# A change to a kernel

A Trainium2 kernel in raw Bass. Each change is traced through the code before it is run; then its result is given, and at the end why.

## The inputs

From the reference program:

~~~python
kernel_name = 'mk_seq_postln_d1_jaxref_r8_6c5482'
~~~

The reference program's inputs, by name, type and shape:

~~~text
L0_attn_x: float32 [32, 256, 128]
L0_attn_W_attn: float32 [384, 128]
L0_attn_W_proj: float32 [128, 128]
L0_attn_lora_attn_A: float32 [128, 64]
L0_attn_lora_attn_B: float32 [64, 384]
L0_attn_lora_proj_A: float32 [128, 64]
L0_attn_lora_proj_B: float32 [64, 128]
L0_attn_bn_gamma: float32 [384]
L0_attn_bn_beta: float32 [384]
L0_ffn_router_ln_scale: float32 [128]
L0_ffn_router_ln_bias: float32 [128]
L0_ffn_router_w: float32 [8, 128]
L0_ffn_router_b: float32 [8]
L0_ffn_expert_ln_scale: float32 [8, 128]
L0_ffn_expert_ln_bias: float32 [8, 128]
L0_ffn_w1: float32 [8, 512, 128]
L0_ffn_b1: float32 [8, 512]
L0_ffn_w2: float32 [8, 128, 512]
L0_ffn_b2: float32 [8, 128]
~~~

## The kernel

This version passes the check below. Parts that the changes do not touch are left out, as marked.

~~~python
import math
from contextlib import ExitStack
import concourse.bass as bass
from concourse import mybir
F32 = mybir.dt.float32
BF16 = mybir.dt.bfloat16
F16 = mybir.dt.float16
I32 = mybir.dt.int32
U32 = mybir.dt.uint32
ALU = mybir.AluOpType
ACT = mybir.ActivationFunctionType
AXX = mybir.AxisListType.X
P = 128
# ... lines 14 to 16 left out
EPS_FFN = 1e-6
class Progress:
    def __init__(self, eng, sem):
        self.eng, self.sem, self.base, self.n = eng, sem, 0, 0
    def did(self, ins):
        ins.then_inc(self.sem, 1)
        self.n += 1
    def settle(self, at=None):
        self.eng.wait_ge(self.sem, self.base + (self.n if at is None else at))
def wait(eng, sem, value):
    if isinstance(value, int) and value <= 0:
        return
    eng.wait_ge(sem, value)
def run_steps(eng, step, total, unroll, front, back, progress=None, per_loop=0):
# ... lines 31 to 33 left out
    if loops:
        start = progress.n if progress else 0
        with eng.Fori(0, loops) as i:
            if progress:
                progress.base = eng.snap(i * per_loop)
# ... lines 39 to 42 left out
        if progress:
            progress.base, progress.n = 0, start + loops * per_loop
    for k in range(front + loops * unroll, total):
        step(k, k % unroll, k // unroll, k)
def build(nc, x, x_t, wide, low, r_b, w1_t, b1_rows, w2_t, b2, out):
    NB, T, C = x.shape
    _, E, H = w1_t.shape
    R = low.shape[0]
    HC = H // P
    NTOK = NB * T
    NT = NTOK // P
    TPB = T // P
    CAP = NTOK + P
    DUMMY = E * CAP
    NB0 = 18
    NTILE0 = NB0 * TPB - (E - 1)
    N1 = NT + E - 1
# ... lines 60 to 62 left out
    NPART = PARTS[1]
# ... lines 64 to 68 left out
    VW = E + P
    W2 = 2 * P + 3
    G2, SQ0, TOK2 = 2 * P, 2 * P + 1, 2 * P + 2
    TRASH = DUMMY + E * P
    queue1 = nc.dram_tensor("queue1", [DUMMY + E * P, W1], F32, kind="Internal").ap()
    queue2 = nc.dram_tensor("queue2", [TRASH + 2 * E * P, W2], F32, kind="Internal").ap()
    with ExitStack() as ctx:
        def sb(name, shape, dt=F32):
            return ctx.enter_context(nc.sbuf_tensor(name, shape, dt))
        def sem(name):
            return ctx.enter_context(nc.semaphore(name))
        bank = [ctx.enter_context(nc.psum_tensor(f"bank{i}", [P, 512], F32)) for i in range(8)]
        xT = sb("xT", [P, NTOK])
        x_all = sb("x_all", [P, NT, XW])
# ... lines 83 to 85 left out
        oh_all = sb("oh_all", [P, NT, 2, E], F16)
        x_int = x_all[:].bitcast(I32)
# ... lines 88 to 103 left out
        before = sb("before", [P, P], F16)
        not_before = sb("not_before", [P, P], F16)
        ones_h = sb("ones_h", [P, P], F16)
        ones = sb("ones", [P, P])
# ... lines 108 to 114 left out
        s_const, s_b1f, s_wr = sem("s_const"), sem("s_b1f"), sem("s_wr")
        s_small, s_go = sem("s_small"), sem("s_go")
        s_dve, s_pool = sem("s_dve"), sem("s_pool")
        CH = 4
        NCH = NT // CH
        pad_rows = sb("pad_rows", [P, E, W1])
        pad2_rows = sb("pad2_rows", [P, E, W2])
        s_x = [sem(f"s_x{c}") for c in range(NCH)]
        XT_B = 4
        s_xt = [sem(f"s_xt{c}") for c in range(NB // XT_B)]
        s_one, s_gram, s_warm = sem("s_one"), sem("s_gram"), sem("s_warm")
# ... lines 126 to 134 left out
        waT, wp, wpT, rwT, lsT, ldT = take(3 * P), take(P), take(P), take(E), take(E), take(E)
# ... lines 136 to 139 left out
        rb = sb("rb", [1, E])
        idle = sb("idle", [P, 6, P])
        wmT = idle[:, 0:3, :].rearrange("p a c -> p (a c)")
        wn = sb("wn", [P, 3, P])
        cov = sb("cov", [P, P + 1])
        scr3 = idle[:, 3:6, :]
# ... lines 146 to 151 stand in the diff
        wpmT = sb("wpmT", [P, P])
        wp2 = sb("wp2", [P, P])
        wp2T = sb("wp2T", [P, VW])
        tv_bc = sb("tv_bc", [P, P])
        MT = sb("MT", [P, P])
        u_z = sb("u_z", [P, 1])
# ... lines 158 to 161 left out
        rls_bc, rlb_bc = sb("rls_bc", [P, P]), sb("rlb_bc", [P, P])
        r_bias = sb("r_bias", [P, E])
# ... lines 164 to 175 left out
        s_w1 = [sem(f"s_w1_{n}") for n in range(-(-E // 3))]
        s_w2, s_wt, s_wc, s_dl, s_fl, s_b1s = [sem(n) for n in ("s_w2", "s_wt", "s_wc", "s_dl", "s_fl", "s_b1s")]
        U = 4
# ... lines 179 to 188 left out
        mx8 = sb("mx8", [P, TPB, 8])
        ix8 = sb("ix8", [P, TPB, 8], U32)
        base_h = sb("base_h", [P, TPB * 2, E], F16)
        ohr = sb("ohr", [P, TPB, 2, E])
        (s_z, s_v, s_zs, s_vs, s_sc, s_mx, s_p, s_pt, s_pts, s_y, s_oh, s_rk, s_pos, s_mv6, s_ln, s_rr, s_ge,
         s_yr) = [sem(n) for n in (
# ... lines 195 to 205 stand in the diff
        start = sb("start", [P, 2, 2, NPART])
        look = sb("look", [P, 2, 2, 2, NPART])
        g_iota = sb("g_iota", [P, NPART])
        j_iota = sb("j_iota", [P, 2])
        cmp = sb("cmp", [P, 2, 2, NPART])
        part_j = sb("part_j", [P, 2, 2])
        pick = sb("pick", [P, 2, 2, NPART])
        picked = sb("picked", [P, 2, 2, 2, NPART])
        tab_w = sb("tab_w", [P, 2, 2, 2, 32])
        tab_p = tab_w[:, :, :, :, 0]
        tab = sb("tab", [P, N1], I32)
# ... lines 217 to 223 left out
        ends_i = sb("ends_i", [1, 2 * E], I32)
        gd = sb("gd", [P, NT])
        e_col = sb("e_col", [P, TPB])
        s_n0, s_tot, s_tabp, s_tabt, s_tab, s_pad, s_zero, s_n0t = [sem(n) for n in (
            "s_n0", "s_tot", "s_tabp", "s_tabt", "s_tab", "s_pad", "s_zero", "s_n0t")]
        s_rows, s_pad2 = [sem(n) for n in ("s_rows", "s_pad2")]
        PROLOGUE = 3
        LIST_AT, LIST_STEPS, TAKE_AT = 8, 12, 22
# ... lines 232 to 237 stand in the diff
        XR, WR = 16, 4
        xg = sb("xg", [P, XR, W2])
        xg_int = xg[:].bitcast(I32)
        xgT = late([P, 2, P])
        w1c = late([P, WR, H])
        hs = late([P, 2, HC, P])
        orow = late([P, XR, W2])
        orow_int = orow.bitcast(I32)
# ... lines 246 to 249 left out
        neg_half = sb("neg_half", [P, 3])
        eps_0, eps_1 = sb("eps_0", [P, 1]), sb("eps_1", [P, 1])
        s_xg = [sem(f"s_xg{i}") for i in range(XR)]
        s_yo = [sem(f"s_yo{i}") for i in range(XR)]
        s_xn, s_gm, s_ac = sem("s_xn"), sem("s_gm"), sem("s_ac")
        s_ve, s_pw, s_on = sem("s_ve"), sem("s_pw"), sem("s_on")
        s_gt, s_gts, s_w1s, s_h, s_hs, s_yy, s_ys = [sem(n) for n in (
            "s_gt", "s_gts", "s_w1s", "s_h", "s_hs", "s_yy", "s_ys")]
        BY_SP, BY_ACT = 3, 3
        s_w1d = [sem(f"s_w1d{i}") for i in range(BY_SP)]
        ln_z = sb("ln_z", [P, 4])
        s_ra = sem("s_ra")
        s_own_pool = sem("s_own_pool")
        def own_wait(eng, s_own):
            eng.sem_inc(s_own, 1)
        zero_col = sb("zero_col", [P, 1])
        def x_row(b, t):
            return x_all[:, b * TPB + t, DATA:DATA + P]
        def x_cols(b, t, first, end):
            return x_all[:, b * TPB + t, first:end]
# ... lines 270 to 273 left out
        def _(sp):
            def load_chunk(c):
                sp.dma_start(x_all[:, c * CH:(c + 1) * CH, DATA:DATA + P], x_chunks[c]).then_inc(s_x[c], 16)
# ... lines 277 to 293 left out
            def pad(e, second):
                n = E + e if second else e
                end = sp.value_load(ends_i[0:1, n:n + 1], min_val=e * CAP, max_val=e * CAP + NTOK)
# ... lines 297 to 309 left out
            sp.wait_ge(s_scat[0], SCAT * NB0)
# ... lines 311 to 323 left out
            sp.wait_ge(s_scat[1], SCAT * (NB - NB0))
# ... lines 325 to 339 left out
        def _(pool):
# ... lines 341 to 343 left out
            pg.did(pool.memset(ones[:], 1.0))
            pg.did(pool.memset(ones_b[:], 1.0))
            pg.did(pool.memset(ones_h[:], 1.0))
            pg.did(pool.memset(cv3[:], 0.0))
            pg.did(pool.iota(base_h[:], [[0, TPB * 2], [CAP // P, E]], base=0, channel_multiplier=0,
                             allow_small_or_imprecise_dtypes=True))
            pg.did(pool.memset(own[:], 0.0))
            pg.did(pool.memset(one_col[:], 1.0))
            pg.did(pool.memset(zero_col[:], 0.0))
            pg.did(pool.memset(mask[:], 0.0))
            pg.did(pool.iota(iota_e[:], [[1, E]], base=0, channel_multiplier=0, allow_small_or_imprecise_dtypes=True))
            pg.did(pool.iota(g_iota[:], [[1, NPART]], base=1, channel_multiplier=0,
# ... lines 356 to 366 stand in the diff
            pg.did(pool.memset(tab_w[:], 0.0))
            pg.did(pool.iota(x_int[:, :, TOK], [[P, NT]], base=0, channel_multiplier=1))
# ... lines 369 to 374 stand in the diff
                pg.did(pool.iota(base[:, 0, c, 0:E], [[CAP, E]], base=0, channel_multiplier=0,
                                 allow_small_or_imprecise_dtypes=True))
            pg.settle()
            pg.did(pool.affine_select(out=ident[:], in_=ones[:], pattern=[[-1, P]], compare_op=ALU.is_equal,
                                      fill=0.0, base=0, channel_multiplier=1))
            pg.did(pool.affine_select(out=mask[:, 0:P], in_=mask[:, 0:P], pattern=[[-1, P]], compare_op=ALU.is_ge,
                                      fill=MASKED, base=0, channel_multiplier=1))
            for n in range(3):
                pg.did(pool.affine_select(out=own[:], in_=own[:], pattern=[[-1, E]], compare_op=ALU.not_equal,
                                          fill=1.0 / C, base=-32 * n, channel_multiplier=1))
                pg.settle()
            pg.did(pool.affine_select(out=before[:], in_=ones_h[:], pattern=[[1, P]], compare_op=ALU.is_gt,
                                      fill=0.0, base=0, channel_multiplier=-1))
            pg.did(pool.affine_select(out=not_before[:], in_=ones_h[:], pattern=[[-1, P]], compare_op=ALU.is_ge,
                                      fill=0.0, base=0, channel_multiplier=1))
            pg.settle()
            pool.sem_inc(s_const, 1)
            def number_pads(first):
                pg.did(pool.iota(pad_rows[:].bitcast(I32)[:, :, POS2 - DATA:POS2 - DATA + 1], [[P, E], [0, 1]],
                                 base=TRASH + first, channel_multiplier=1))
                pg.did(pool.iota(pad2_rows[:].bitcast(I32)[:, :, TOK2:TOK2 + 1], [[P, E], [0, 1]],
                                 base=NTOK + first, channel_multiplier=1))
                pg.settle()
            pg.did(pool.memset(pad_rows[:], 0.0))
            pg.did(pool.memset(pad2_rows[:], 0.0))
            pg.settle()
            pg.did(pool.memset(pad_rows[:, :, ROOT0 - DATA:ROOT0 - DATA + 1], 1.0))
# ... lines 402 to 409 stand in the diff
                pool.sem_inc(s_pad2, 1)
            def part_transfers():
                pg.settle()
                pg.did(pool.memset(idle[:, 0:3, :], 0.0))
            def gate(b):
                here = of_batch(b)
                pool.wait_ge(s_oh, b + 1)
                pg.did(pool.tensor_tensor(x_all[:, here, GE], e_col[:], gd[:, here], ALU.pow))
            def scatter(b):
# ... lines 419 to 423 left out
                for t in range(TPB):
                    part_transfers()
                    own_wait(pool, s_own_pool)
                    pool.indirect_dma_start(
                        out=queue1, out_offset=bass.IndirectOffsetOnAxis(x_int[:, b * TPB + t, POS1:POS1 + 1], 0),
                        in_=x_all[:, b * TPB + t, DATA:DATA + W1], in_offset=None).then_inc(s_scat[b >= NB0], 16)
            carried = {}
            def carry(j):
# ... lines 432 to 434 left out
                pg.did(pool.tensor_tensor(orow[:, slot, SQ0:SQ0 + 1], sd, sd, ALU.mult))
# ... lines 436 to 447 left out
            def root(j):
                pool.wait_ge(s_ve, j - N1 + 1)
                at = slice(j % 4, j % 4 + 1)
                pool.tensor_tensor(r_z[:, at], ve_z[:, at], neg_half[:, 0:1], ALU.pow).then_inc(s_pw, 1)
# ... lines 452 to 463 left out
            for b in range(NB):
                scatter(b)
                if b == NB0:
# ... lines 467 to 480 left out
        s_fold_pe, s_fold_dve = sem("s_fold_pe"), sem("s_fold_dve")
        @block.tensor
        def _(pe):
            mm, tr = pe.matmul, pe.transpose
            gram = bank[7][:, 0:P + 1]
            pe.wait_ge(s_warm, 1)
            for n in range(N_WARM):
                mm(bank[6][:, 0:P], warm[:], warm[:], start=True, stop=True)
            def fold_round(r):
                wait(pe, s_fold_dve, r)
                if r == 0:
                    pe.wait_ge(s_small, 16 * N_SMALL)
                    for a in range(3):
                        mm(bank[4][:, a * P:(a + 1) * P], aB[:, a * P:(a + 1) * P], aAT, start=True, stop=True)
                    last = mm(bank[2][:, 0:P], pB, pAT, start=True, stop=True)
                else:
                    pe.wait_ge(s_const, 1)
# ... lines 498 to 509 stand in the diff
                    pe.wait_ge(s_fl, 1)
                    pe.wait_ge(s_b1s, 1)
                wait(pe, s_wc, e if e > W1_FIRST else e - W1_FIRST + 1)
                mm(fold_bank(e)[:], fold_l[:, e, :], w1r[:, e], start=True, stop=False)
                mm(fold_bank(e)[:], pick_b[:, e, :], b1s[:], start=False, stop=True).then_inc(s_wt, 1)
            for c in range(NCH):
                pe.wait_ge(s_x[c], 16)
                if c == 0:
                    pe.wait_ge(s_one, 1)
                for t in range(CH):
                    r = c * CH + t
                    last = mm(gram, x_all[:, r, DATA:DATA + P], x_all[:, r, DATA:DATA + P + 1], start=(r == 0),
                              stop=(r == NT - 1))
# ... lines 523 to 528 stand in the diff
                          stop=True)
            last.then_inc(s_proj, 1)
            mm(bank[2][:, 3 * P + 2 * E:3 * P + 3 * E], wp2[:], wvvT[:, 0:E], start=True, stop=True).then_inc(s_wr, 1)
            for e in range(W1_FIRST):
                fold_w1(e)
            pe.wait_ge(s_qk, 1)
            mm(bank[2][:, 0:P], wn[:, 0, :], wn[:, 1, :], start=True, stop=True)
            mm(bank[2][:, P:P + 1], wn[:, 1, :], t01[:], start=True, stop=True).then_inc(s_m, 1)
            pe.wait_ge(s_qk, 2)
            mm(bank[3][:, 0:VW], wn[:, 2, :], wp2T[:], start=True, stop=True)
            mm(bank[3][:, VW:2 * VW], tv_bc[:], wp2T[:], start=True, stop=True).then_inc(s_vw, 1)
            tally = bank[7][:, 0:TPB * 2 * E]
            def add(weights, first, last, columns):
                return mm(columns, weights[:], oh_all[:, first:last + 1].rearrange("p t k e -> p (t k e)"),
                          start=False, stop=False, skip_group_check=True)
            mm(tally, ones_h[:], base_h[:].rearrange("p t e -> p (t e)"), start=True, stop=False,
               skip_group_check=True)
            def count_batch(b):
                add(not_before, b * TPB, b * TPB + 1, tally)
                return add(ones_h, b * TPB + 1, b * TPB + 1, tally[:, 0:2 * E])
            def make_z(b):
# ... lines 550 to 552 left out
                mm(bank[0][:, 0:T], MT[:], xT[:, b * T:(b + 1) * T], start=True, stop=True).then_inc(s_z, 1)
            def start_v(b):
                wait(pe, s_vs, b)
                mm(bank[1][:, 0:TPB * (E + VW)], ones_b[:], cv3[:], start=True, stop=False)
            def make_v(b):
                for t in range(TPB):
                    last = mm(bank[1][:, t * (E + VW):(t + 1) * (E + VW)], xT[:, b * T + t * P:b * T + (t + 1) * P],
                              wvvT[:], start=False, stop=(t == TPB - 1))
                last.then_inc(s_v, 1)
            def scores(b, s):
# ... lines 563 to 566 left out
                mm(sc[:, 0:P], zT[:, s, 0:P], x0, start=True, stop=True)
                mm(sc[:, P:2 * P], zT[:, s, P:T], x1, start=True, stop=True)
                mm(sc[:, 2 * P:3 * P], zT[:, s, P:T], x0, start=True, stop=True).then_inc(s_sc, 1)
            def turn_p(b):
# ... lines 571 to 575 left out
                for n in range(3):
                    last = tr(bank[4][:, n * P:(n + 1) * P], pr[:, s, n, :], ident[:])
                last.then_inc(s_pt, 1)
            def attend(b):
# ... lines 580 to 584 left out
                mm(bank[5][:, 0:VW], prT[:, s, 0, :], v0, start=True, stop=True)
                mm(bank[5][:, VW:2 * VW], prT[:, s, 2, :], v0, start=True, stop=False)
                mm(bank[5][:, VW:2 * VW], prT[:, s, 1, :], v1, start=False, stop=True).then_inc(s_y, 1)
            def rank(b):
# ... lines 589 to 591 left out
                if b:
                    add(not_before, here - TPB, here - 1, tally)
                    add(ones_h, here - 1, here, tally)
                else:
                    add(ones_h, here, here, tally[:, 2 * E:4 * E])
                add(before, here, here + 1, tally).then_inc(s_rk, 1)
# ... lines 598 to 626 left out
            def attend_step(k, q, use, known):
# ... lines 628 to 635 left out
                if has[1]:
                    turn_p(k - 1)
                if has[-1]:
                    make_v(ahead)
                    scores(ahead, ahead % 2)
                if has[1]:
# ... lines 642 to 651 stand in the diff
                pe.wait_ge(s_tabp, g + 1)
                mm(bank[6][:, 0:P], tab_w[:, g].rearrange("p c k n -> p (c k n)"), ident[:], start=True,
                   stop=True).then_inc(s_tabt, 1)
            first_steps()
            for k in range(PROLOGUE, NB):
                attend_step(k, k % U, k // U, k)
            def ffn_step(k, q, use, known):
                if known is None or known >= 2:
                    e = pe.value_load(tab_e(k - 2), min_val=0, max_val=E - 1)
                if known is None or known < NTILE:
# ... lines 662 to 668 left out
                if known is None or 0 <= known - 1 < NTILE:
# ... lines 670 to 676 left out
                    for h in range(HC):
                        last = mm(bank[2 + s][:, h * P:(h + 1) * P], w1c[:, (q - 1) % WR, h * P:(h + 1) * P],
                                  xgT[:, s, :], start=True, stop=True)
                    last.then_inc(s_h, 1)
                if known in PE_STEP_AT_TILE:
                    step = PE_STEP_AT_TILE[known]
                    attend_step(step, step % U, 0, step)
                if known is None or 0 <= known - 2 < NTILE:
# ... lines 685 to 689 left out
                    if known == 3:
                        pe.wait_ge(s_yr, NB)
                    for h in range(HC):
                        last = mm(bank[4 + s][:, 0:P], hs[:, s, h, :],
                                  w2T[:, bass.ds(e, 1), h, :].rearrange("p a d -> p (a d)"),
                                  start=(h == 0), stop=(h == HC - 1))
                    last.then_inc(s_yy, 1)
                if known == 7:
                    pe.wait_ge(s_pos, NB)
                    count_batch(NB - 1).then_inc(s_tot, 1)
                if known == TAKE_AT - 2:
                    spread_table(1)
                if known is not None and known + 1 == NTILE0:
# ... lines 703 to 712 left out
            def keep_warm(n):
                for _ in range(n):
                    mm(bank[6][:, 0:P], warm[:], warm[:], start=True, stop=True)
            last_steps()
            pe.wait_ge(s_tab, 1)
            keep_warm(8)
            pe.wait_ge(s_w2, 16 * E)
            for k in range(2, NTILE + 2):
                ffn_step(k, k % (2 * WR), k // (2 * WR), k)
        @block.scalar
# ... lines 723 to 732 stand in the diff
            act.wait_ge(s_dl, 1)
            for e in range(E):
                last = act.activation(fold_l[:, e, :], ident[:], ACT.Identity, bias=dl[:, e:e + 1],
                                      scale=lsT[:, e:e + 1])
            last.then_inc(s_fl, 1)
# ... lines 738 to 743 stand in the diff
            def copy_z(b):
                act.wait_ge(s_z, b + 1)
                wait(act, s_sc, b - 1)
                cp(zT[:, b % 2, :], bank[0][:, 0:T], bias=u_z[:]).then_inc(s_zs, 1)
            def copy_v(b):
                act.wait_ge(s_v, b + 1)
# ... lines 750 to 753 left out
            def roots(b, gated=None):
# ... lines 755 to 757 left out
                act.activation(lnv[:, s, :, 1], var, ACT.Ln, bias=eps_0[:])
                act.activation(lnv[:, s, :, 0], var, ACT.Ln, bias=eps_1[:],
                               scale=1.0 + EPS_FFN).then_inc(s_ln, 1)
# ... lines 761 to 763 left out
                act.activation(x_all[:, of_batch(b), ROOT:ROOT0 + 1], lnv[:, s], ACT.Exp, scale=-0.5).then_inc(s_rr, 1)
# ... lines 765 to 768 left out
            def exponentials(b):
# ... lines 770 to 773 left out
                act.activation(pr[:, s, 0, :], masked[:, s, 0:P], ACT.Exp, bias=nmax[:, s, 0:1], scale=-1.0,
                               accum_out=rsum[:, b % U, 0:1])
                act.activation(pr[:, s, 1:3, :].rearrange("p t c -> p (t c)"), masked[:, s, P:3 * P], ACT.Exp,
                               bias=nmax[:, s, 1:2], scale=-1.0, accum_out=rsum[:, b % U, 1:2]).then_inc(s_p, 1)
# ... lines 778 to 811 left out
            def gate(b):
                act.wait_ge(s_oh, b + 1)
                act.activation(x_all[:, of_batch(b), GE], gd[:, of_batch(b)], ACT.Exp).then_inc(s_ge, 1)
# ... lines 815 to 819 left out
            def fetch_w1(k, q):
                e = act.value_load(tab_e(k), min_val=0, max_val=E - 1)
                wait(act, s_h, k - WR + 1)
                cp(w1c[:, q % WR, :], w1T[:, bass.ds(e, 1), :].rearrange("p a h -> p (a h)"),
                   bias=zero_col[:]).then_inc(s_w1s, 1)
            def copy_turned(k, q):
                act.wait_ge(s_gt, k + 1)
                wait(act, s_h, k - 1)
                cp(xgT[:, q % 2, :], bank[q % 2][:, 0:P], bias=one_col[:]).then_inc(s_gts, 1)
# ... lines 829 to 837 left out
            def ffn_step(k, q, use, known):
# ... lines 839 to 842 left out
                if known is None or 0 <= known - 1 < NTILE:
# ... lines 844 to 848 left out
            act.preload_act_table_set("gelu_and_others")
            def root(j):
# ... lines 851 to 853 left out
                act.activation(ln_z[:, at], ve_z[:, at], ACT.Ln, bias=zero_col[:]).then_inc(s_ln, 1)
                act.wait_ge(s_ln, NB + n + 1)
                act.activation(r_z[:, at], ln_z[:, at], ACT.Exp, scale=-0.5).then_inc(s_ra, 1)
# ... lines 857 to 861 left out
            act.preload_act_table_set("natural_log_exp_and_others")
# ... lines 863 to 865 left out
        def _(v):
            pg = Progress(v, s_dve)
            def op(ins):
                pg.did(ins)
            v.wait_ge(s_const, 1)
            def fold_round(r):
                v.wait_ge(s_fold_pe, r + 1)
                if r == 0:
                    op(v.tensor_tensor(wmT.rearrange("c (i a) -> c a i", a=3),
                                       bank[4][:, 0:3 * P].rearrange("c (a i) -> c a i", a=3),
                                       waT.rearrange("c (i a) -> c a i", a=3), ALU.add))
                    op(v.tensor_tensor(wpmT[:], bank[2][:, 0:P], wpT, ALU.add))
                else:
                    op(v.tensor_copy(wp2T[:, E:VW], bank[2][:, P:2 * P]))
                    op(v.tensor_copy(wp2[:], bank[2][:, 2 * P:3 * P]))
# ... lines 881 to 887 stand in the diff
            op(v.tensor_tensor(dl[:], ldT, lsT, ALU.subtract))
            op(v.tensor_scalar(rls_bc[:], ones[:], rls, 1.0 / C, ALU.mult, ALU.mult))
            op(v.tensor_scalar(rlb_bc[:], ones[:], rlb, None, ALU.mult))
            pg.settle()
            op(v.tensor_scalar(dl[:], dl[:], 1.0 / C, None, ALU.mult))
            pg.settle()
            v.sem_inc(s_dl, 1)
            op(v.tensor_copy(pick_b[:], own[:].unsqueeze(2).to_broadcast([P, E, P])))
# ... lines 896 to 900 left out
            op(v.tensor_tensor(b1f[:], b1f[:], b1p[:], ALU.subtract))
# ... lines 902 to 906 left out
            op(v.tensor_tensor(b1f[:], b1f[:], b1p[:], ALU.subtract))
# ... lines 908 to 912 left out
            v.tensor_scalar(cov[:], bank[7][:, 0:P + 1], 1.0 / NTOK, None, ALU.mult).then_inc(s_cov, 1)
            v.wait_ge(s_proj, 1)
            pj = bank[3][:, 0:3 * (P + 1)].rearrange("p (g c) -> p g c", g=3)
            for g in range(3):
                op(v.tensor_tensor_reduce(scr3[:, g, :], pj[:, g, 0:P], wn[:, g, :], 1.0, EPS_BN, ALU.mult, ALU.add,
                                          bn[:, MSQ, g:g + 1]))
            op(v.tensor_copy(bn[:, MEAN_Y, :], pj[:, :, P]))
            pg.settle()
            op(v.tensor_tensor(bn[:, SQ, :], bn[:, MEAN_Y, :], bn[:, MEAN_Y, :], ALU.mult))
            pg.settle()
# ... lines 923 to 928 stand in the diff
            op(v.scalar_tensor_tensor(out=s01[:], in0=bn[:, SCALE, 0:1], scalar=float(C) ** -0.5, in1=bn[:, SCALE, 1:2],
                                      op0=ALU.mult, op1=ALU.mult))
            op(v.tensor_tensor(bn[:, SQ, :], bn[:, MEAN_Y, :], bn[:, SCALE, :], ALU.mult))
            pg.settle()
            op(v.tensor_scalar(wn[:, 0, :], wn[:, 0, :], s01[:], None, ALU.mult))
            op(v.tensor_tensor(bn[:, SHIFT, :], gb[:, 1, :], bn[:, SQ, :], ALU.subtract))
            pg.settle()
            op(v.scalar_tensor_tensor(out=t01[:], in0=bn[:, SHIFT, 0:1], scalar=float(C) ** -0.5, in1=bn[:, SCALE, 1:2],
                                      op0=ALU.mult, op1=ALU.mult))
            pg.settle()
            v.sem_inc(s_qk, 1)
            op(v.tensor_scalar(wn[:, 2, :], wn[:, 2, :], bn[:, SCALE, 2:3], None, ALU.mult))
            op(v.tensor_scalar(tv_bc[:], ones[:], bn[:, SHIFT, 2:3], None, ALU.mult))
# ... lines 942 to 953 left out
            def split_constant(n):
                op(v.tensor_copy(cvp[:, n, :], cv[:]))
                pg.settle()
                op(v.tensor_copy(cv3[32 * n:32 * n + 1, :].rearrange("p (t c) -> p t c", t=TPB)[:, :, E:E + VW],
                                 cvp[32 * n:32 * n + 1, n, :].unsqueeze(1).to_broadcast([1, TPB, VW])))
                if n < 2:
                    op(v.tensor_tensor(cv[:], cv[:], cvp[:, n, :], ALU.subtract))
                pg.settle()
            split_constant(0)
            rkb = bank[7][:, 0:TPB * 2 * E].rearrange("p (t k e) -> p t k e", k=2, e=E)
            def one_hots(b):
                return oh_all[:, of_batch(b), :, :]
            def row_max(b):
# ... lines 967 to 969 left out
                v.tensor_tensor_reduce(masked[:, s, 0:P], bank[2 + s][:, 0:P], mask[:, 0:P], -1.0, -MASKED, ALU.add,
                                       ALU.min, nmax[:, s, 0:1])
                v.tensor_tensor_reduce(masked[:, s, P:3 * P], bank[2 + s][:, P:3 * P], mask[:], -1.0, -MASKED, ALU.add,
# ... lines 973 to 976 left out
            def residual(b):
                v.wait_ge(s_y, b + 1)
                pg.settle()
                for t in range(TPB):
                    last = v.scalar_tensor_tensor(
                        out=x_cols(b, t, 0, VW), in0=bank[5][:, t * VW:(t + 1) * VW],
                        scalar=rinv[:, b % 2, t:t + 1], in1=x_cols(b, t, 0, VW), op0=ALU.mult, op1=ALU.add)
                last.then_inc(s_yr, 1)
# ... lines 985 to 988 left out
                for t in range(TPB):
                    last = v.bn_aggr(x_cols(b, t, MEAN, MEAN + 2), st6[:, t, :])
                last.then_inc(s_mv6, 1)
            def logits(b, t):
                op(v.scalar_tensor_tensor(out=lg[:, t, :], in0=x_cols(b, t, 0, E), scalar=x_cols(b, t, ROOT, ROOT + 1),
                                          in1=r_bias[:], op0=ALU.mult, op1=ALU.add))
# ... lines 995 to 1003 left out
                invert(1)
            def attend_step(k, q, use, known):
                has = {d: 0 <= k - d < NB for d in (0, 1, 2, 3, 4)}
                b2, s2, b3, s3, b4 = k - 2, k % 2, k - 3, (k - 3) % 2, k - 4
                if known == COUNT0 + 9:
# ... lines 1009 to 1016 stand in the diff
                    for t in range(TPB):
                        last = v.scalar_tensor_tensor(
                            out=x_cols(b2, t, 0, VW), in0=bank[5][:, t * VW:(t + 1) * VW],
                            scalar=rinv[:, s2, t:t + 1], in1=x_cols(b2, t, 0, VW), op0=ALU.mult, op1=ALU.add)
                    last.then_inc(s_yr, 1)
# ... lines 1022 to 1036 left out
                if has[2]:
                    pg.settle(made_st)
                    for t in range(TPB):
                        last = v.bn_aggr(x_cols(b2, t, MEAN, MEAN + 2), st6[:, t, :])
                    last.then_inc(s_mv6, 1)
                if has[3]:
                    pg.settle(made_mx)
                    op(v.tensor_tensor(gd[:, of_batch(b3)], mx8[:, :, 1], mx8[:, :, 0], ALU.subtract))
# ... lines 1045 to 1054 stand in the diff
                    pg.settle(made_ix)
                    v.tensor_tensor(one_hots(b3), iota_e[:].unsqueeze(1).unsqueeze(1).to_broadcast([P, TPB, 2, E]),
                                    ix8[:, :, 0:2].unsqueeze(3).to_broadcast([P, TPB, 2, E]),
                                    ALU.is_equal).then_inc(s_oh, 1)
                if has[4]:
                    pg.settle(made_ohr)
                    with nc.allow_low_precision(reason="whole numbers below 2**24"):
                        v.tensor_reduce(x_int[:, of_batch(b4), POS1:POS2 + 1], ohr[:], AXX, ALU.add).then_inc(s_pos, 1)
                if has[1]:
                    invert(k - 1)
            listed = [0]
            N_TILES = (NTILE0, N1 - NTILE0)
            def spread_parts(g):
                n = PARTS[g] - 1
                for c in range(2):
                    tiles_of = tiles[:, FULL, c, :] if g == 0 else count[:, c].rearrange("p a e -> p (a e)")
                    op(v.tensor_tensor_scan(out=start[:, g, c, 1:n + 1], data0=ones[:, 0:n], data1=tiles_of,
                                            initial=float(g * NTILE0), op0=ALU.mult, op1=ALU.add))
            def compare_parts(g):
                n = PARTS[g]
                op(v.tensor_tensor(cmp[:, g, :, 0:n], j_iota[:, g:g + 1].unsqueeze(1).to_broadcast([P, 2, n]),
                                   start[:, g, :, 0:n], ALU.is_ge))
                op(v.scalar_tensor_tensor(out=look[:, g, :, 0, 0:n], in0=start[:, g, :, 0:n], scalar=-float(P),
                                          in1=base[:, g, :, 0:n], op0=ALU.mult, op1=ALU.add))
            def count_parts(g):
                op(v.tensor_reduce(part_j[:, g, :], cmp[:, g, :, 0:PARTS[g]], AXX, ALU.add))
            def pick_part(g):
                n = PARTS[g]
                op(v.tensor_tensor(pick[:, g, :, 0:n], g_iota[:, 0:n].unsqueeze(1).to_broadcast([P, 2, n]),
                                   part_j[:, g, :].unsqueeze(2).to_broadcast([P, 2, n]), ALU.is_equal))
            def take_part(g):
                n = PARTS[g]
                op(v.tensor_tensor(picked[:, g, :, :, 0:n], pick[:, g, :, 0:n].unsqueeze(2).to_broadcast([P, 2, 2, n]),
                                   look[:, g, :, :, 0:n], ALU.mult))
            def sum_part(g):
                op(v.tensor_reduce(tab_p[:, g], picked[:, g, :, :, 0:PARTS[g]], AXX, ALU.add))
            def finish_table(g):
                op(v.scalar_tensor_tensor(out=tab_p[:, g, :, 0], in0=j_iota[:, g:g + 1].to_broadcast([P, 2]),
# ... lines 1093 to 1131 stand in the diff
                op(v.tensor_copy(tab[:, g * NTILE0:g * NTILE0 + N_TILES[g]], bank[6][:, 0:N_TILES[g]]))
                pg.settle()
                v.sem_inc(s_tab, 1)
            PARTS_OF_TABLE = (spread_parts, compare_parts, count_parts, pick_part, take_part, sum_part, finish_table)
            def list_second_group(n):
                first = base[:, 0, :, 0:E]
# ... lines 1138 to 1144 stand in the diff
                if n in range(1, LIST_STEPS):
# ... lines 1146 to 1156 stand in the diff
                    op(v.scalar_tensor_tensor(out=base[:, 1, :, E:2 * E], in0=tiles[:, UP], scalar=float(P), in1=first,
                                              op0=ALU.mult, op1=ALU.add))
                if n == 3:
                    op(v.tensor_tensor(count[:, :, 1, :], tiles[:, ALL], tiles[:, UP], ALU.subtract))
                if 4 <= n < 11:
                    PARTS_OF_TABLE[n - 4](1)
# ... lines 1163 to 1168 left out
            def add_bias(j):
                e = v.value_load(tab_e(j), min_val=0, max_val=E - 1)
                v.wait_ge(s_yy, j + 1)
                v.tensor_tensor(yt[:, j % 2, :], bank[4 + j % 2][:, 0:P], b2_bc[:, bass.ds(e * P, P)],
                                ALU.add).then_inc(s_ys, 1)
            def normalise(j):
                slot = j % XR
                v.wait_ge(s_xg[slot], j // XR * 16 + 16)
                v.tensor_scalar(orow[:, slot, 0:P], xg[:, slot, 0:P], xg[:, slot, MEAN - DATA:MEAN - DATA + 1],
                                xg[:, slot, ROOT - DATA:ROOT - DATA + 1], ALU.subtract, ALU.mult).then_inc(s_xn, 1)
            def column(j, c):
                return xg[:, j % XR, c - DATA:c - DATA + 1]
            def gate_sum(j):
                op(v.scalar_tensor_tensor(out=column(j, POS1), in0=column(j, GE), scalar=1.0, in1=column(j, ROOT0),
                                          op0=ALU.add, op1=ALU.mult))
# ... lines 1184 to 1187 left out
            def gate_second(j):
                v.wait_ge(s_gm, j + 1)
                op(v.tensor_tensor(orow[:, j % XR, G2:G2 + 1], column(j, GE), column(j, POS1), ALU.mult))
            def first_result(j):
                slot = j % XR
                v.wait_ge(s_ys, j + 1)
                v.scalar_tensor_tensor(out=orow[:, slot, P:2 * P], in0=yt[:, j % 2, :], scalar=column(j, POS1),
                                       in1=xg[:, slot, 0:P], op0=ALU.mult, op1=ALU.add).then_inc(s_ac, 1)
            def total(j):
                slot = j % XR
                v.wait_ge(s_ys, j + 1)
                op(v.scalar_tensor_tensor(out=zt[:, j % 4, :], in0=yt[:, j % 2, :], scalar=xg[:, slot, G2:G2 + 1],
                                          in1=xg[:, slot, P:2 * P], op0=ALU.mult, op1=ALU.add))
# ... lines 1201 to 1206 left out
            def variance(j):
                pg.settle()
                v.scalar_tensor_tensor(out=ve_z[:, j % 4:j % 4 + 1], in0=xg[:, j % XR, SQ0:SQ0 + 1], scalar=EPS_POST,
                                       in1=mv_z[:, j % 4, 1:2], op0=ALU.mult, op1=ALU.add).then_inc(s_ve, 1)
            def finish(j):
# ... lines 1212 to 1215 left out
                v.tensor_scalar(orow[:, j % XR, 0:P], zt[:, j % 4, :], mv_z[:, j % 4, 0:1], r_z[:, j % 4:j % 4 + 1],
                                ALU.subtract, ALU.mult).then_inc(s_on, 1)
# ... lines 1218 to 1300 left out
~~~

## The check

Each version is built for the chip and then run in the instruction-level simulator with its race detector on. The run must end, and the outputs must be finite and agree with the reference within bounds. A version can fail by a data race, a semaphore race, a deadlock, NaN or inf, wrong values, a read of memory that it has not written, or a refusal by the build. The simulator fills memory that was never written with NaN and refuses most reads of bytes that still belong to an earlier tile. The race detector takes semaphore waits and drains, with what follows from them, as order. Queue order serves between TensorE's matmuls and transposes, except in the row-tile case below; on another engine it does not order a compute instruction's write after an earlier compute instruction's read, whatever the distance. It also counts as data races, when nothing orders them, two engines on one PSUM bank and 32-partition quadrant, reads included; two matmuls from different row tiles of one tiling mode into one bank and quadrant; and two Pool instructions in which different Q7 cores both read or both write the same 16 partitions, the cores being counted from each operand's start partition. A wait on an engine's compute instruction covers its earlier compute instructions. Most reads of SBUF or PSUM bytes last written under another tensor's name are refused, padding included.

## Change 1, to the kernel above

~~~diff
--- before.py
+++ after.py
@@ -146,6 +146,8 @@
         bn = sb("bn", [P, 5, 3])
         MSQ, SCALE, MEAN_Y, SQ, SHIFT = range(5)
         rstd = sb("rstd", [P, 3])
+        ln_var = sb("ln_var", [P, 3])
+        s_rbias, s_lnvar = sem("s_rbias"), sem("s_lnvar")
         s01, t01 = sb("s01", [P, 1]), sb("t01", [P, 1])
         s_cov, s_proj, s_var, s_rstd, s_qk, s_m, s_vw, s_mt, s_cv = [sem(n) for n in (
             "s_cov", "s_proj", "s_var", "s_rstd", "s_qk", "s_m", "s_vw", "s_mt", "s_cv")]
@@ -195,11 +197,13 @@
             "s_z", "s_v", "s_zs", "s_vs", "s_sc", "s_mx", "s_p", "s_pt", "s_pts", "s_y", "s_oh", "s_rk",
             "s_pos", "s_mv6", "s_ln", "s_rr", "s_ge", "s_yr")]
         s_scat = [sem("s_scat0"), sem("s_scat1")]
-        n0_h = sb("n0_h", [P, 2 * E], F16)
-        n0 = sb("n0", [P, 2, E])
+        n0_row = sb("n0_row", [1, 2, E])
+        base_row = sb("base_row", [1, 2, E])
+        halves = sb("halves", [P, 2, 2, E])
+        BELOW, WHOLE = 127.0 / 256, 2.0 ** 23
         base = sb("base", [P, 2, 2, NPART])
         FULL, UP, ALL = range(3)
-        tiles_i, tiles_s = sb("tiles_i", [P, 3, 2, E], I32), sb("tiles_s", [P, 3, 2, E], I32)
+        raised = sb("raised", [P, 2, E])
         tiles = sb("tiles", [P, 3, 2, E])
         reach, used = sb("reach", [P, 2, E + 1]), sb("used", [P, 2, E])
         count = sb("count", [P, 2, 2, E])
@@ -232,6 +236,7 @@
         PE_STEP_AT_TILE = {2: NB + 2, 4: NB + 3}
         DVE_STEP_AT_TILE = {1: NB + 2, 3: NB + 3}
         COUNT0 = NB0 + 3
+        LIST0_AT = COUNT0 + 3
         LATE_GE = 2
         CARRY_AHEAD = 2
         s_padd = sem("s_padd")
@@ -356,11 +361,17 @@
                              allow_small_or_imprecise_dtypes=True))
             for g in range(2):
                 last = PARTS[g] - 1
-                pg.did(pool.iota(look[:, g, 0, 1, 0:last], [[0, g + 1], [1, E]], base=0, channel_multiplier=0,
-                                 allow_small_or_imprecise_dtypes=True))
-                pg.did(pool.iota(look[:, g, 1, 1, 0:last], [[0, g + 1], [1, E]], base=0, channel_multiplier=0,
-                                 allow_small_or_imprecise_dtypes=True))
-                pg.did(pool.memset(look[:, g, :, 1, last:last + 1], E - 1.0))
+                if g == 0:
+                    pg.did(pool.iota(look[:, 0, :, 0, 0:1], [[0, 2], [0, 1]], base=0, channel_multiplier=P,
+                                     allow_small_or_imprecise_dtypes=True))
+                    pg.did(pool.memset(look[:, 0, :, 1, 1:last], 1.0))
+                    pg.did(pool.memset(look[:, 0, :, 1, 0:last + 1:last], 0.0))
+                else:
+                    pg.did(pool.iota(look[:, g, 0, 1, 0:last], [[0, g + 1], [1, E]], base=0, channel_multiplier=0,
+                                     allow_small_or_imprecise_dtypes=True))
+                    pg.did(pool.iota(look[:, g, 1, 1, 0:last], [[0, g + 1], [1, E]], base=0, channel_multiplier=0,
+                                     allow_small_or_imprecise_dtypes=True))
+                    pg.did(pool.memset(look[:, g, :, 1, last:last + 1], E - 1.0))
                 pg.did(pool.memset(base[:, g, :, last:last + 1], float(DUMMY)))
                 pg.did(pool.memset(start[:, g, :, 0:1], float(g * NTILE0)))
             pg.did(pool.memset(neg_half[:], -0.5))
@@ -369,6 +380,8 @@
             pg.did(pool.memset(e_col[:], math.e))
             pg.did(pool.memset(eps_0[:], EPS_POST))
             pg.did(pool.memset(eps_1[:], EPS_POST * EPS_FFN))
+            pg.did(pool.iota(base_row[:], [[0, 2], [CAP // P, E]], base=0, channel_multiplier=0,
+                             allow_small_or_imprecise_dtypes=True))
             pg.did(pool.iota(j_iota[:], [[NTILE0, 2]], base=0, channel_multiplier=1, allow_small_or_imprecise_dtypes=True))
             pg.did(pool.iota(part[:], [[0, 1]], base=0, channel_multiplier=1, allow_small_or_imprecise_dtypes=True))
             for c in range(2):
@@ -402,8 +415,6 @@
             pg.did(pool.memset(pad2_rows[:, :, SQ0:SQ0 + 1], 1.0))
             number_pads(0)
             pool.sem_inc(s_rows, 1)
-            pool.wait_ge(s_var, 1)
-            pool.tensor_tensor(rstd[:], bn[:, MSQ, :], neg_half[:], ALU.pow).then_inc(s_rstd, 1)
             def second_pads():
                 pool.wait_ge(s_zero, 32)
                 number_pads(E * P)
@@ -498,12 +509,10 @@
                     mm(bank[2][:, P:2 * P], wp, wpmT[:], start=True, stop=True)
                     mm(bank[2][:, 2 * P:3 * P], wpmT[:], wp, start=True, stop=True)
                     mm(bank[2][:, 3 * P:3 * P + E], rls_bc[:], rwT, start=True, stop=True)
-                    mm(bank[2][:, 3 * P + E:3 * P + 2 * E], rlb_bc[:], rwT, start=True, stop=False)
-                    mm(bank[2][:, 3 * P + E:3 * P + 2 * E], ones[0:1, :], rb[:], start=False, stop=True)
                     for g in range(3):
                         last = tr(bank[5][:, g * P:(g + 1) * P], wmT[:, g * P:(g + 1) * P], ident[:])
                 last.then_inc(s_fold_pe, 1)
-            ROUND_AFTER_CHUNK = {4: 0, 9: 1}
+            ROUND_AFTER_CHUNK = {6: 0, 10: 1}
             def fold_w1(e):
                 pe.wait_ge(s_w1[e // 3], 16 * len(range(E)[e // 3 * 3:e // 3 * 3 + 3]))
                 if e == 0:
@@ -523,6 +532,8 @@
                 if c in ROUND_AFTER_CHUNK:
                     fold_round(ROUND_AFTER_CHUNK[c])
             last.then_inc(s_gram, 1)
+            mm(bank[2][:, 3 * P + E:3 * P + 2 * E], rlb_bc[:], rwT, start=True, stop=False)
+            mm(bank[2][:, 3 * P + E:3 * P + 2 * E], ones[0:1, :], rb[:], start=False, stop=True).then_inc(s_rbias, 1)
             pe.wait_ge(s_cov, 1)
             for g in range(3):
                 last = mm(bank[3][:, g * (P + 1):(g + 1) * (P + 1)], wmT[:, g * P:(g + 1) * P], cov[:], start=True,
@@ -642,10 +653,11 @@
                     attend(k - 1)
                 if k == PROLOGUE:
                     fold_w1(E - 1)
-                if known == COUNT0:
+                if known == COUNT0 + 2:
                     pe.wait_ge(s_wc, E)
                     pe.wait_ge(s_n0, 1)
-                    mm(bank[6][:, 0:2 * E], ones_h[:], n0_h[:], start=True, stop=True).then_inc(s_n0t, 1)
+                    mm(bank[6][:, 0:2 * E], ones[0:1, :], n0_row[:].rearrange("p k e -> p (k e)"), start=True,
+                       stop=True).then_inc(s_n0t, 1)
                 if known == COUNT0 + 7:
                     spread_table(0)
             def spread_table(g):
@@ -723,10 +735,11 @@
         def _(act):
             def cp(out_, in_, bias=0.0):
                 return act.activation(out_, in_, ACT.Identity, bias=bias)
+            act.preload_act_table_set("natural_log_exp_and_others")
+            act.wait_ge(s_x[1], 16)
             act.dma_start(low_s[:], low).then_inc(s_small, 16)
             act.dma_start(wide_s[:], wide).then_inc(s_small, 16)
             act.dma_start(rb[:], r_b.unsqueeze(0)).then_inc(s_small, 16)
-            act.preload_act_table_set("natural_log_exp_and_others")
             act.wait_ge(s_x[4], 16)
             act.dma_start(b1f[:], b1_rows).then_inc(s_b1f, 16)
             act.wait_ge(s_const, 1)
@@ -738,6 +751,10 @@
             def copy_w1(e):
                 act.wait_ge(s_wt, e + 1)
                 cp(w1T[:, e, :], fold_bank(e)[:], bias=zero_col[:]).then_inc(s_wc, 1)
+            act.wait_ge(s_var, 1)
+            act.activation(ln_var[:], bn[:, MSQ, :], ACT.Ln, bias=zero_col[:]).then_inc(s_lnvar, 1)
+            act.wait_ge(s_lnvar, 1)
+            act.activation(rstd[:], ln_var[:], ACT.Exp, scale=-0.5).then_inc(s_rstd, 1)
             for e in range(W1_FIRST):
                 copy_w1(e)
             act.wait_ge(s_mt, 1)
@@ -881,7 +898,6 @@
                     op(v.tensor_copy(wn[:].rearrange("p a c -> p (a c)"), bank[5][:, 0:3 * P]))
                     op(v.scalar_tensor_tensor(out=wvvT[:, 0:E], in0=rwT, scalar=rls,
                                               in1=bank[2][:, 3 * P:3 * P + E], op0=ALU.mult, op1=ALU.subtract))
-                    op(v.tensor_copy(r_bias[:], bank[2][:, 3 * P + E:3 * P + 2 * E]))
                 pg.settle()
                 v.sem_inc(s_fold_dve, 1)
             v.wait_ge(s_small, 16 * N_SMALL)
@@ -923,6 +939,8 @@
             v.tensor_tensor(bn[:, MSQ, :], bn[:, MSQ, :], bn[:, SQ, :], ALU.subtract).then_inc(s_var, 1)
             v.wait_ge(s_wr, 1)
             op(v.tensor_copy(wp2T[:, 0:E], bank[2][:, 3 * P + 2 * E:3 * P + 3 * E]))
+            v.wait_ge(s_rbias, 1)
+            op(v.tensor_copy(r_bias[:], bank[2][:, 3 * P + E:3 * P + 2 * E]))
             v.wait_ge(s_rstd, 1)
             op(v.tensor_tensor(bn[:, SCALE, :], rstd[:], gb[:, 0, :], ALU.mult))
             pg.settle()
@@ -1009,8 +1027,8 @@
                     take_table(0)
                 if has[0]:
                     row_max(k)
-                if known >= COUNT0:
-                    list_first_group(2 * (known - COUNT0))
+                if known >= LIST0_AT:
+                    list_first_group(2 * (known - LIST0_AT))
                 if has[2]:
                     v.wait_ge(s_y, b2 + 1)
                     pg.settle()
@@ -1045,10 +1063,13 @@
                     for t in range(TPB):
                         op(v.max_index(ix8[:, t, :], mx8[:, t, :], lg[:, t, :]))
                     made_ix = pg.n
-                if known >= COUNT0:
-                    list_first_group(2 * (known - COUNT0) + 1)
+                if known >= LIST0_AT:
+                    list_first_group(2 * (known - LIST0_AT) + 1)
                 if has[4]:
                     v.wait_ge(s_rk, b4 + 1)
+                    if b4 == NB0:
+                        v.scalar_tensor_tensor(out=n0_row[:], in0=rkb[0:1, 0], scalar=1.0 / P, in1=base_row[:],
+                                               op0=ALU.mult, op1=ALU.subtract).then_inc(s_n0, 1)
                     op(v.tensor_tensor(ohr[:], one_hots(b4), rkb, ALU.mult))
                     made_ohr = pg.n
                 if has[3]:
@@ -1093,39 +1114,28 @@
                                           scalar=float(P), in1=tab_p[:, g, :, 0], op0=ALU.mult, op1=ALU.add))
             def list_first_group(n):
                 if n == 0:
-                    pg.settle()
-                    with nc.allow_low_precision(reason="whole numbers up to NT"):
-                        v.tensor_reduce(n0_h[:], oh_all[:, 0:NB0 * TPB].rearrange("p t k e -> p (k e) t"),
-                                        AXX, ALU.add).then_inc(s_n0, 1)
+                    v.wait_ge(s_n0t, 1)
+                    counts = bank[6][:, 0:2 * E].rearrange("p (c e) -> p c e", c=2)
+                    op(v.tensor_scalar(halves[:, FULL], counts, -BELOW, WHOLE, ALU.add, ALU.add))
+                    op(v.tensor_scalar(halves[:, UP], counts, BELOW, WHOLE, ALU.add, ALU.add))
+                if n in range(1, 7):
+                    pg.settle(listed[0])
+                if n == 1:
+                    op(v.tensor_scalar(tiles[:, FULL:ALL], halves[:], -WHOLE, None, ALU.add))
                 if n == 2:
-                    v.wait_ge(s_n0t, 1)
-                    op(v.tensor_copy(n0[:].rearrange("p c e -> p (c e)"), bank[6][:, 0:2 * E]))
-                if n in range(3, 14):
-                    pg.settle(listed[0])
+                    spread_parts(0)
+                    op(v.tensor_scalar(look[:, 0, :, 0, 1:E + 1], tiles[:, FULL], -float(P), float(CAP), ALU.mult, ALU.add))
                 if n == 3:
-                    op(v.tensor_copy(tiles_i[:, FULL], n0[:]))
-                    op(v.tensor_scalar(tiles_i[:, UP], n0[:], P - 1.0, None, ALU.add))
+                    op(v.tensor_tensor(cmp[:, 0, :, 0:E + 1], j_iota[:, 0:1].unsqueeze(1).to_broadcast([P, 2, E + 1]),
+                                       start[:, 0, :, 0:E + 1], ALU.is_ge))
                 if n == 4:
-                    op(v.tensor_scalar(tiles_s[:, FULL:ALL], tiles_i[:, FULL:ALL], P.bit_length() - 1, None,
-                                       ALU.logical_shift_right))
+                    op(v.tensor_tensor(picked[:, 0, :, :, 0:E + 1],
+                                       cmp[:, 0, :, 0:E + 1].unsqueeze(2).to_broadcast([P, 2, 2, E + 1]),
+                                       look[:, 0, :, :, 0:E + 1], ALU.mult))
                 if n == 5:
-                    op(v.tensor_copy(tiles[:, FULL:ALL], tiles_s[:, FULL:ALL]))
+                    sum_part(0)
+                listed[0] = pg.n
                 if n == 6:
-                    spread_parts(0)
-                if n == 7:
-                    compare_parts(0)
-                if n == 8:
-                    count_parts(0)
-                if n == 9:
-                    pick_part(0)
-                if n == 10:
-                    take_part(0)
-                if n == 11:
-                    sum_part(0)
-                if n == 12:
-                    finish_table(0)
-                listed[0] = pg.n
-                if n == 13:
                     v.sem_inc(s_tabp, 1)
             def take_table(g):
                 v.wait_ge(s_tabt, g + 1)
@@ -1138,7 +1148,7 @@
                 if n == 0:
                     v.wait_ge(s_tot, 1)
                     ends = bank[7][:, 0:2 * E].rearrange("p (c e) -> p c e", c=2)
-                    op(v.scalar_tensor_tensor(out=tiles_i[:, ALL], in0=ends, scalar=P - 1.0, in1=first,
+                    op(v.scalar_tensor_tensor(out=raised[:], in0=ends, scalar=P * BELOW, in1=first,
                                               op0=ALU.add, op1=ALU.subtract))
                     op(v.tensor_copy(ends_i[:], bank[7][0:1, 0:2 * E]))
                     op(v.tensor_scalar(reach[:], start[:, 0, :, 0:E + 1], float(NTILE0), None, ALU.min))
@@ -1146,11 +1156,10 @@
                     pg.settle()
                 if n == 1:
                     v.sem_inc(s_pad, 1)
-                    op(v.tensor_scalar(tiles_s[:, ALL], tiles_i[:, ALL], P.bit_length() - 1, None,
-                                       ALU.logical_shift_right))
+                    op(v.tensor_scalar(raised[:], raised[:], 1.0 / P, WHOLE, ALU.mult, ALU.add))
                     op(v.tensor_tensor(used[:], reach[:, :, 1:E + 1], reach[:, :, 0:E], ALU.subtract))
                 if n == 2:
-                    op(v.tensor_copy(tiles[:, ALL], tiles_s[:, ALL]))
+                    op(v.tensor_scalar(tiles[:, ALL], raised[:], -WHOLE, None, ALU.add))
                     op(v.tensor_tensor(count[:, :, 0, :], tiles[:, UP], used[:], ALU.subtract))
                     op(v.scalar_tensor_tensor(out=base[:, 1, :, 0:E], in0=used[:], scalar=float(P), in1=first,
                                               op0=ALU.mult, op1=ALU.add))
~~~

### Trace

1. Hunks in order.
- New `ln_var` [P,3], `s_rbias`, `s_lnvar`.
- `n0_h`, `n0` become `n0_row`, `base_row` [1,2,E] and `halves`; `tiles_i/s` become `raised`; `BELOW`, `WHOLE`.
- `LIST0_AT = COUNT0 + 3` = 24 (`NB0` 18, `COUNT0` 21).
- Pool: new set-up of `look[:, 0]`; iota of `base_row`; the `pow` into `rstd` and its `s_var` wait are removed.
- PE: the two router-bias matmuls (bank 2, columns 3P+E..3P+2E) leave fold round 1 and follow `s_gram`, with `s_rbias`; fold rounds move to chunks 6 and 10.
- PE: the count matmul into bank 6 moves to step 23 and reads `ones[0:1]`, `n0_row`.
- ACT: earlier table preload, wait on `s_x[1]`; Ln and Exp produce `rstd`.
- DVE: the `r_bias` copy moves behind `s_rbias`.
- DVE: `list_first_group` starts at step 24; `n0_row` is written from bank 7 at `b4 == NB0`.
- DVE: the first table is rewritten in 7 sub-steps; the second group rounds in float.

2. Bank 2, the moved bias matmuls. DVE round 1 runs after `v.wait_ge(s_fold_pe, 2)` and reads bank 2 over all 128 partitions: `tensor_copy(wp2T[:, E:VW], bank[2][:, P:2 * P])`, `tensor_copy(wp2[:], bank[2][:, 2 * P:3 * P])` and the `wvvT` op on `bank[2][:, 3 * P:3 * P + E]`. It ends with `pg.settle()` and `v.sem_inc(s_fold_dve, 1)`, giving value 2.
In the passing code the bias matmuls stood before `last.then_inc(s_fold_pe, 1)`, so they finished before those reads. Now they follow `last.then_inc(s_gram, 1)` and write bank 2 on 128 partitions (`rlb_bc` is [P,P]).
Question: does a PE wait between round 1 and these matmuls cover DVE's round 1?
PE sequence: `fold_round(1)` waits `s_fold_dve >= 1` (DVE round 0 only) and `s_const`, then raises `s_fold_pe` to 2. The loop continues with chunks 11, 12, and so on, each waiting on `s_x[c]` only, a DMA semaphore of `load_chunk`. Then `s_gram`, then the two matmuls. `pe.wait_ge(s_cov, 1)` comes after them.
That `s_cov` wait is what protected the later bank-2 write (`s_wr` matmul) in the passing code: DVE writes `cov` after its earlier work, and a wait on that instruction covers earlier DVE instructions. The new matmuls sit one line ahead of it.
Does `s_x[c]` carry order from DVE? The printed `load_chunk` is a plain `dma_start` with no wait; the SP lines that call it are left out. No printed line ties it to `s_fold_dve`.
The Trainium skill, "PSUM — Partial Sum Buffer", states that two engines on one bank and quadrant collide even at disjoint columns. The columns differ here (3P+E.. against P..3P+E), and that does not help. Finding: PE write against DVE reads of bank 2, with no printed wait between them.

3. Placement of DVE's round 1. The calls of DVE's `fold_round` are among lines left out. Round 1 writes `wn`, which DVE reads after `s_proj`, and `wp2`, which the `s_wr` matmul reads with only `s_cov` as printed cover; so round 1 lies before the `cov` op. It can start only after chunk 10 on PE, and the bias matmuls wait on nothing it produces. The two are concurrent for the detector on every schedule.

4. Operands of the moved matmuls. `rlb_bc` is written by DVE before `s_dl`; round 1 already reads `rls_bc` from the same group under `s_fold_dve >= 1`, and PE has passed that wait. `rb` is covered by `s_small` in round 0. `start=True` clears bank 2's bits, but no group is open there. Sound.

5. `r_bias` copy. DVE waits `s_wr`, then `s_rbias`, then reads bank 2. The next PE write to bank 2 follows `pe.wait_ge(s_qk, 1)`, raised after `pg.settle()` that counts this `op`. Closed by `s_qk`.

6. `rstd` on ACT. `act.wait_ge(s_var, 1)`, Ln, `s_lnvar`, Exp with scale -0.5, `s_rstd`: x^-0.5 as before. `zero_col` is covered by `act.wait_ge(s_const, 1)`. Cycle test: `s_var` needs `s_proj`, which PE raises before `fold_w1(0)`, so it needs no `s_wc`; it needs `s_cov` and `s_gram`. ACT's `fold_l` work precedes and needs `s_dl`. `act.wait_ge(s_x[1], 16)` delays the small loads, and PE round 0 comes after chunk 6. No cycle appears in printed lines. Pool lost its `s_var` wait; its later `scatter` waits are left out.

7. `n0_row`. At DVE step 22, `b4` = 18. After `s_rk >= 19` the tally's tile-0 columns hold base_h·128 plus all tokens of batches 0..17; at partition 0 `before` adds nothing for tile 0. So `rkb[0:1, 0]` = e·CAP + count, and ·1/128 − e·CAP/128 gives count/128, exact in fp32. The following `ohr` op and `s_pos` cover this bank-7 read for PE's next `rank`. PE step 23 waits `s_n0` from DVE step 22; DVE step 24 waits `s_n0t`. Forward only.

8. Rounding. `BELOW` = 63.5/128. count 128: 1 − 0.496 rounds to 1; 1.496 rounds to 1. count 255: 1.496 gives floor 1; 2.488 gives ceiling 2. count 129: 1.504 gives 2. count 0: −0.496 + 2^23 lies below 2^23, where spacing is 0.5, and gives −0.5 for FULL; counts below about 32 do the same. That needs an expert with under 32 picks among 4608 tokens, data dependent. `raised`: (count + 63.5)/128 + 2^23 is never below 2^23; ceiling is right.

9. First table. With `last` = E: `look[..,0,0]` = 128p, entries 1..E = CAP − 128·tiles; the masked sum gives 128p + m·CAP − 128·start, as before. For the dummy part the sum is E·CAP + 128(p − total) rather than a formula on `base[...last]`; it equals the old value, DUMMY − 128·start + 128p. Expert index: ones at 1..E−1, zeros at 0 and E, giving m, capped at E−1. `0:last + 1:last` and `1:last` are disjoint; all use partitions from 0. Sub-steps 1..6 each `pg.settle(listed[0])`; `s_tabp` rises at step 27, PE spreads at 28, DVE takes at 30. `tiles[:, FULL:ALL]` and `halves` are both [P,2,2,E]. All entries read are written.

10. Weighing. The bank-2 conflict of steps 2 and 3 arises in the prologue, holds on every schedule as far as printed lines show, and is met before the tables. The −0.5 rounding is possible only on rare data and later. The run is expected to stop on a data race between the moved bias matmuls and DVE's round-1 reads of bank 2; only an unprinted wait would close it.

Verdict before the run: it fails with a data race (chance of passing: 15 in 100).

### Result

The version failed with a data race.

~~~text
PsumBankConflict: PSUM bank conflict (core 0): PE WRITE(bank2) and the earlier DVE READ(bank2) both use PSUM bank 2, partitions 0-31, and nothing orders them: the earlier instruction is DVE instruction #14 and engine PE is only synchronized with DVE instructions through #7.
Prior Instruction I-16250 : DVE TensorScalarPtr out=[dt.float32@wvvT_set:[[144, 128], [1, 8]]] in=[dt.float32@wide_s_set+640:[[672, 128], [1, 8]], dt.float32@wide_s_set+670:[[672, 128], [1, 1]], dt.float32@bank2_set+384:[[512, 128], [1, 8]]] op0=AluOpType.mult reverse0=False op1=AluOpType.subtract reverse1=False apply_transpose=False is_tensor_scalar_addr=False is_scalar_tensor_tensor=True is_tensor_tensor_scan=False negate_second_output=False  update:S[s_dve]++1
Current Instruction I-4379 :  PE Matmult out=[dt.float32@bank2_set+392:[[512, 128], [1, 8]]] in=[dt.float32@wide_s_set+640:[[672, 128], [1, 8]], dt.float32@rlb_bc_set:[[128, 128], [1, 128]]] start_tensor_calc=True stop_tensor_calc=False tile_size=(128, 128) tile_position=(0, 0) 
~~~

## Trying a fix

Steps 2 and 3 found it. The PE write at bank 2, offset 392, is the moved `rlb_bc` matmul; DVE #14, reading `bank2` at 384, is round 1's `wvvT` op, and PE is synchronized only through DVE #7. The matmuls need `s_cov`, whose producer follows round 1, as cover.

~~~diff
--- before.py
+++ after.py
@@ -533,6 +533,4 @@
                     fold_round(ROUND_AFTER_CHUNK[c])
             last.then_inc(s_gram, 1)
-            mm(bank[2][:, 3 * P + E:3 * P + 2 * E], rlb_bc[:], rwT, start=True, stop=False)
-            mm(bank[2][:, 3 * P + E:3 * P + 2 * E], ones[0:1, :], rb[:], start=False, stop=True).then_inc(s_rbias, 1)
             pe.wait_ge(s_cov, 1)
             for g in range(3):
@@ -540,4 +538,6 @@
                           stop=True)
             last.then_inc(s_proj, 1)
+            mm(bank[2][:, 3 * P + E:3 * P + 2 * E], rlb_bc[:], rwT, start=True, stop=False)
+            mm(bank[2][:, 3 * P + E:3 * P + 2 * E], ones[0:1, :], rb[:], start=False, stop=True).then_inc(s_rbias, 1)
             mm(bank[2][:, 3 * P + 2 * E:3 * P + 3 * E], wp2[:], wvvT[:, 0:E], start=True, stop=True).then_inc(s_wr, 1)
             for e in range(W1_FIRST):
~~~

Both matmuls now follow `pe.wait_ge(s_cov, 1)`, which covers DVE's round 1, and precede the `s_wr` matmul, so DVE reads bank 2 only after all three writes. No new wait is added, so no cycle arises. Remaining risks are faults the first hid: Pool's removed `s_var` wait before it clears `idle`, whose other cover is left out, the new table arithmetic, and the rare -0.5 of step 8. A pass is likely. Chance of passing: 80 in 100.

The patched version passed the check.

The run bears out that the bias matmuls are safe behind `pe.wait_ge(s_cov, 1)`; PE itself raises `s_proj`, which orders nothing for it here. The version was not run on a chip. It is a cure and adds no wait. That alone does not exclude a cycle, since `s_rbias` now rises behind `s_cov`; there is none here because DVE raises `s_cov` before it waits for `s_rbias`. It gives up their overlap with DVE's `cov` op. "The matmuls need `s_cov`" is too narrow: `pe.wait_ge(s_fold_dve, 2)` at the old place would also cover round 1, untested. That `cov` follows round 1 rests, by step 3, on left-out calls.

## Why change 1 failed

The rule that decides is in the check's description and in the Trainium skill, "PSUM — Partial Sum Buffer": two engines on one bank and quadrant collide even at disjoint columns. Before the change the matmuls preceded `last.then_inc(s_fold_pe, 1)`, which DVE awaits before reading. On a chip an overlap would raise the collision error and could corrupt `wvvT`; whether the timing produces that overlap was not tested.

The trace in hindsight. Step 2 decided it. Steps 2 and 3 rested on left-out lines (SP's calls of `load_chunk`, the place of DVE's `fold_round` calls); the message settles that no wait covered the read, and the pass agrees with step 3's placing of round 1 before `cov`. Step 6 left Pool's `scatter` waits open, and step 9 assumed `last` = E from the unprinted `PARTS`. The second fault of step 8, −0.5 for counts up to 31, also stands in the patched version; that pass shows only that the outputs for these inputs agreed with the reference.

To carry over. When a matmul is moved past the increment that its bank's readers wait on, list every DVE or ScalarE access to that PSUM bank in the quadrants that the matmul writes, whatever the columns. Check for each that a PE wait placed before the new position covers it, or that the access itself waits for the moved matmul, as the `r_bias` copy does.
